# A change to a kernel

A Trainium2 kernel in Tile for eight cores. Each change is traced through the code before it is run; then its result is given, and at the end why.

## The reference

~~~python
import numpy as np
import jax
import jax.numpy as jnp
def _softmax(x, axis=-1):
    return jax.nn.softmax(x, axis=axis)
def _gelu(x):
    return jax.nn.gelu(x, approximate=True)
def _silu(x):
    return jax.nn.silu(x)
def _sigmoid(x):
    return jax.nn.sigmoid(x)
def _layernorm(x, axis=-1, eps=1e-05):
    m = jnp.mean(x, axis=axis, keepdims=True)
    v = jnp.var(x, axis=axis, keepdims=True)
    return (x - m) / jnp.sqrt(v + eps)
def _scatter_add(tgt, idx, src, axis=0):
    return tgt.at[idx].add(src)
def _segment_sum(src, seg, n):
    return jax.ops.segment_sum(src, seg, n)
kernel_name = 'mk_adj_resnorm_d2_adj_r2_eb8da8'
def setup_float32(seed: int=0):
    np.random.seed(seed)
    _w = jnp.asarray
    def _rec_inputs():
        import jax
        import jax.numpy as jnp
        _gk = jax.random.key(0)
        x = 0.0001732 + 1 * jax.random.normal(jax.random.fold_in(_gk, 1), (5120, 64), jnp.float32)
        _a = jax.random.bernoulli(jax.random.fold_in(_gk, 2), 0.0015625, (5120, 5120))
        _af = _a.astype(jnp.float32)
        _af = _af * jax.random.uniform(jax.random.fold_in(_gk, 3), (5120, 5120), jnp.float32, 0.05, 0.02)
        adj = _af
        return (x, adj)
    x, adj = _rec_inputs()
    def _L0_gnn_setup():
        import jax, jax.numpy as jnp
        import numpy as np
        N_USERS = 2048
        N_ITEMS = 3072
        EMB = 64
        LN_EPS = 1e-05
        key = jax.random.key(0)
        ks = jax.random.split(key, 10)
        N = N_USERS + N_ITEMS
        ego = jax.random.normal(ks[0], (N, EMB), jnp.float32)
        adj = (jax.random.uniform(ks[1], (N, N), jnp.float32) < 0.01).astype(jnp.float32) * 0.02
        xav = float(np.sqrt(6.0 / (EMB + EMB)))
        W_u = jax.random.uniform(ks[2], (EMB, EMB), jnp.float32, -xav, xav)
        W_i = jax.random.uniform(ks[3], (EMB, EMB), jnp.float32, -xav, xav)
        diag_u = jax.random.uniform(ks[4], (N_USERS,), jnp.float32, 0.99, 1.01)
        diag_i = jax.random.uniform(ks[5], (N_ITEMS,), jnp.float32, 0.99, 1.01)
        par_u = jax.random.uniform(ks[6], (2,), jnp.float32, 0.0, 0.99)
        par_i = jax.random.uniform(ks[7], (2,), jnp.float32, 0.0, 0.99)
        ln_gamma = jnp.ones((EMB,), jnp.float32)
        ln_beta = jnp.zeros((EMB,), jnp.float32)
        return {'ego_embeddings': ego, 'adj': adj, 'W_u': W_u, 'diag_u': diag_u, 'par_u': par_u, 'W_i': W_i, 'diag_i': diag_i, 'par_i': par_i, 'ln_gamma': ln_gamma, 'ln_beta': ln_beta}
    _L0_gnn_all = _L0_gnn_setup()
    _L0_gnn_in = {k: v for k, v in _L0_gnn_all.items() if k in ('W_u', 'diag_u', 'par_u', 'W_i', 'diag_i', 'par_i', 'ln_gamma', 'ln_beta')}
    del _L0_gnn_all
    def _L1_gnn_setup():
        import jax, jax.numpy as jnp
        import numpy as np
        N, IN_F, OUT_F, K = (8192, 64, 64, 4)
        key = jax.random.key(0)
        k1, k2, k3 = jax.random.split(key, 3)
        x = jax.random.normal(k1, (N, IN_F), dtype=jnp.float32)
        L_scaled = jax.random.normal(k2, (N, N), dtype=jnp.float32) / np.sqrt(N)
        fan_in, fan_out = (K * IN_F, OUT_F)
        bound = np.sqrt(6.0 / (fan_in + fan_out))
        weight = jax.random.uniform(k3, (K, IN_F, OUT_F), dtype=jnp.float32, minval=-bound, maxval=bound)
        bias = jnp.zeros((OUT_F,), dtype=jnp.float32)
        return {'x': x, 'L_scaled': L_scaled, 'weight': weight, 'bias': bias}
    _L1_gnn_all = _L1_gnn_setup()
    _L1_gnn_in = {k: v for k, v in _L1_gnn_all.items() if k in ('weight', 'bias')}
    del _L1_gnn_all
    return {'x': x, 'adj': adj, 'L0_gnn_W_u': _L0_gnn_in['W_u'], 'L0_gnn_diag_u': _L0_gnn_in['diag_u'], 'L0_gnn_par_u': _L0_gnn_in['par_u'], 'L0_gnn_W_i': _L0_gnn_in['W_i'], 'L0_gnn_diag_i': _L0_gnn_in['diag_i'], 'L0_gnn_par_i': _L0_gnn_in['par_i'], 'L0_gnn_ln_gamma': _L0_gnn_in['ln_gamma'], 'L0_gnn_ln_beta': _L0_gnn_in['ln_beta'], 'L1_gnn_weight': _L1_gnn_in['weight'], 'L1_gnn_bias': _L1_gnn_in['bias']}
def reference_float32(x, adj, L0_gnn_W_u, L0_gnn_diag_u, L0_gnn_par_u, L0_gnn_W_i, L0_gnn_diag_i, L0_gnn_par_i, L0_gnn_ln_gamma, L0_gnn_ln_beta, L1_gnn_weight, L1_gnn_bias):
    import jax
    import jax.numpy as jnp
    def _L0_gnn_ref(ego_embeddings, adj, W_u, diag_u, par_u, W_i, diag_i, par_i, ln_gamma, ln_beta):
        import jax, jax.numpy as jnp
        import numpy as np
        N_USERS = 2048
        N_ITEMS = 3072
        EMB = 64
        LN_EPS = 1e-05
        nu = diag_u.shape[0]
        res = ego_embeddings
        ego_u = ego_embeddings[:nu]
        ego_i = ego_embeddings[nu:]
        u = par_u[0] * par_u[1] * (diag_u[:, None] * ego_u @ W_u) + ego_u
        i = par_i[0] * par_i[1] * (diag_i[:, None] * ego_i @ W_i) + ego_i
        e = jnp.concatenate([u, i], axis=0)
        h = adj @ (adj.T @ e)
        mu = jnp.mean(h, axis=-1, keepdims=True)
        var = jnp.var(h, axis=-1, keepdims=True)
        out = (h - mu) * jax.lax.rsqrt(var + LN_EPS) * ln_gamma + ln_beta + res
        return out
    def _L1_gnn_ref(x, L_scaled, weight, bias):
        import jax, jax.numpy as jnp
        import numpy as np
        N, IN_F, OUT_F, K = (8192, 64, 64, 4)
        Tx_prev2 = x
        Tx_prev1 = L_scaled @ x
        out = Tx_prev2 @ weight[0]
        if K > 1:
            out = out + Tx_prev1 @ weight[1]
        for k in range(2, K):
            Tx_curr = 2.0 * (L_scaled @ Tx_prev1) - Tx_prev2
            out = out + Tx_curr @ weight[k]
            Tx_prev2, Tx_prev1 = (Tx_prev1, Tx_curr)
        return out + bias
    x = _layernorm(x + _L0_gnn_ref(x, adj, L0_gnn_W_u, L0_gnn_diag_u, L0_gnn_par_u, L0_gnn_W_i, L0_gnn_diag_i, L0_gnn_par_i, L0_gnn_ln_gamma, L0_gnn_ln_beta), axis=-1)
    x = _layernorm(x + _L1_gnn_ref(x, adj, L1_gnn_weight, L1_gnn_bias), axis=-1)
    return x
_drawn_inputs = setup_float32
def setup_float32(seed=0):
    import zlib
    import numpy as np
    out = dict(_drawn_inputs(seed))
    spreads = {'L0_gnn_ln_gamma': (1.0, 0.2), 'L0_gnn_ln_beta': (0.0, 0.1), 'L1_gnn_bias': (0.0, 0.1)}
    factors = {'L0_gnn_diag_u': 8.0, 'L0_gnn_W_i': 6.213, 'L0_gnn_diag_i': 8.0}
    for name, (base, spread) in spreads.items():
        noise = np.random.default_rng([zlib.crc32(name.encode()), seed]).standard_normal(out[name].shape)
        drawn = base * np.exp(spread * noise) if base else spread * noise
        out[name] = jnp.asarray(drawn.astype(out[name].dtype))
    for name, factor in factors.items():
        out[name] = (out[name] * factor).astype(out[name].dtype)
    return out
def setup_inputs():
    return {k: jnp.asarray(v).astype(jnp.bfloat16) for k, v in setup_float32(0).items()}
def reference(**inputs):
    out = reference_float32(**{k: v.astype(jnp.float32) for k, v in inputs.items()})
    return jax.tree.map(lambda v: v.astype(jnp.bfloat16), out)
~~~

## The kernel

This version passes the check below.

~~~python
from concourse import mybir, bass
from concourse.masks import make_identity
BF = mybir.dt.bfloat16
F32 = mybir.dt.float32
ALU = mybir.AluOpType
ACTF = mybir.ActivationFunctionType
AX = mybir.AxisListType
ENG = mybir.EngineType
HOLD = 12
CORES = ("core_a", "core_b", "hbm")
def input_shard_spec():
    return {"adj": (CORES, None), "x": (CORES, None)}
def kernel(tc, ins, outs):
    nc = tc.nc
    with tc.sbuf_pool(name="sb", bufs=1) as sb, tc.sbuf_pool(name="wk", bufs=2) as wk, tc.psum_pool(
        name="ps", bufs=1
    ) as ps:
        ex = lambda n: [sb.tile([128, 8, 64], BF, name=f"{n}{t}") for t in range(5)]
        bufs = [ex(n) for n in ("zr", "zv", "va", "vb", "vc", "every")]
        bia = sb.tile([128, 64], BF, name="bia")
        parts = body(tc, nc, ins, outs[0], sb, wk, ps, bufs, bia)
        next(parts)
        with tc.manual_schedule(engines={ENG.PE, ENG.Activation, ENG.DVE, ENG.SP, ENG.Pool}):
            for part, (received, sems) in enumerate(((bufs[:2], 9), (bufs[2:4], 9), (bufs[4:5], 4), (bufs[5:], 5))):
                shared = [r[:] for rr in received for r in rr]
                with tc.collective(
                    replica_groups=[list(range(8))],
                    shared_outs=shared,
                    shared_ins=[bia[:]] if part == 1 else [],
                    sems=sems,
                ) as cc:
                    try:
                        parts.send(cc)
                    except StopIteration:
                        pass
def body(tc, nc, ins, out, sb, wk, ps, bufs, bia):
    cc = yield
    zr, zv, va, vb, vc, every = bufs
    vecs = [zv, va, vb, vc]
    adj = ins["adj"]
    def obank(b):
        return ps.tile([128, 512], F32, name=f"o{b}", tag=f"o{b}", bufs=1)
    def sbank(k):
        return ps.tile([128, 512], F32, name=f"s{k}", tag=f"s{k}", bufs=1)
    turn = [0]
    def small():
        turn[0] += 1
        return sbank(turn[0] % 3)
    together = {}
    for part in (
        "r0 r2 z0,r1 r3 z2,r4 z1 z3 z4",
        "a0 a1 a2 a3 a4 b0 b1,b2 b3,b4",
        "c0,c1,c2 c3 c4",
        "e0 e1,e2 e3 e4",
    ):
        for n, names in enumerate(part.split()):
            group = [n, set(names.split(",")), 0, []]
            for name in names.split(","):
                together[name] = group
    def exchange(name, dst, src, whole=None, source=None, **pattern):
        group = together[name]
        sem = cc.sems[group[0]]
        group[2] += cc.remote_dma_broadcast_einops(dst, src, remote_sem=sem, local_sem=cc.sems[-1], **pattern)
        sent.append(src if source is None else source)
        group[1].remove(name)
        group[3].append(dst if whole is None else whole)
        if not group[1]:
            cc.wait_inc(sem, group[2], acquire=group[3])
    sent = []
    def all_sent():
        inc = len(sent) * P.remote_dma_broadcast_local_sem_inc
        cc.wait_inc(cc.sems[-1], inc, acquire_for_writing=sent, block_collective=True)
        sent.clear()
    mm = nc.tensor.matmul
    V, S, P = nc.vector, nc.scalar, nc.gpsimd
    DRU = sb.tile([40, 128], BF, name="DRU")
    DRI = sb.tile([40, 128], BF, name="DRI")
    V.memset(DRU[:], 0.0)
    V.memset(DRI[:], 0.0)
    XO = sb.tile([128, 5, 64], BF, name="XO")
    Wst = sb.tile([128, 64], BF, name="Wst")
    par = sb.tile([128, 2], BF, name="par")
    A = sb.tile([128, 5, 5120], BF, name="A")
    av = adj[:, :].rearrange("(t i) c -> i t c", t=5)
    ld = nc.sync.dma_start
    loads = []
    def ldA(g0, g1, t0=0, t1=5):
        loads.append(ld(out=A[:, t0:t1, 128 * g0 : 128 * g1], in_=av[:, t0:t1, 128 * g0 : 128 * g1]))
        return loads[-1]
    ldA(0, 2)
    ld(out=XO[:], in_=ins["x"][:, :].rearrange("(t i) f -> i t f", t=5))
    ld(out=DRU[0:16, :], in_=ins["L0_gnn_diag_u"][:].rearrange("(g i) -> g i", i=128))
    ld(out=DRI[16:40, :], in_=ins["L0_gnn_diag_i"][:].rearrange("(g i) -> g i", i=128))
    ldA(2, 5)
    ld(out=Wst[0:64, :], in_=ins["L0_gnn_W_u"][:, :])
    ld(out=Wst[64:128, :], in_=ins["L0_gnn_W_i"][:, :])
    for a, b in ((5, 7), (7, 10), (10, 14), (14, 16), (16, 18)):
        ldA(a, b)
    late = lambda **k: P.dma_start(**k)
    ident = sb.tile([128, 128], BF, name="ident")
    make_identity(nc, ident[:])
    late(out=par[0:64, :], in_=ins["L0_gnn_par_u"][:].unsqueeze(0).broadcast_to([64, 2]))
    late(out=par[64:128, :], in_=ins["L0_gnn_par_i"][:].unsqueeze(0).broadcast_to([64, 2]))
    WK = sb.tile([128, 4, 64], BF, name="WK")
    gam = sb.tile([128, 64], BF, name="gam")
    bet = sb.tile([128, 64], BF, name="bet")
    def late_loads():
        for k, (dst, src) in enumerate(
            (
                (WK[0:64], ins["L1_gnn_weight"][:, :, :].rearrange("k i o -> i k o")),
                (WK[64:128], ins["L1_gnn_weight"][:, :, :].rearrange("k i o -> i k o")),
            )
        ):
            d = nc.sync.dma_start(out=dst, in_=src)
            if k == 0:
                tc.add_manual_dep(
                    d.ins,
                    st["ZS"].ins.name,
                    mybir.DependencyInfo(mybir.DependencyClass.Sync, mybir.DependencyReason.DATA),
                    reason="the last exchange of z goes first",
                )
    def late_loads2():
        late(out=gam[:], in_=ins["L0_gnn_ln_gamma"][:].unsqueeze(0).broadcast_to([128, 64]))
        late(out=bet[:], in_=ins["L0_gnn_ln_beta"][:].unsqueeze(0).broadcast_to([128, 64]))
    XB = sb.tile([128, 5, 64], F32, name="XB")
    RM = sb.tile([128, 2, 64], F32, name="RM")
    RC = sb.tile([128, 2, 64], BF, name="RC")
    w3m = sb.tile([128, 64], F32, name="w3m")
    rs = sb.tile([128, 2], F32, name="rs")
    TX = sb.tile([128, 5, 128], BF, name="TX")
    lo, hi = slice(0, 64), slice(64, 128)
    eps = sb.tile([128, 1], F32, name="eps")
    warm = sb.tile([128, 1], F32, name="warm")
    zero = sb.tile([128, 128], BF, name="zero")
    V.memset(zero[:], 0.0)
    heat = obank(4)
    for _ in range(24):
        mm(heat[:, 0:128], lhsT=zero[:], rhs=zero[:], start=True, stop=True)
    V.memset(eps[:], 1e-5)
    S.activation(out=warm[:], in_=eps[:], func=ACTF.Sqrt, bias=eps[:], scale=1.0)
    pid = V.partition_id()
    AT = sb.tile([128, 40, 640], BF, name="AT")
    tev = {}
    tbank = {}
    ob = [2]
    def nextbank():
        ob[0] += 1
        return obank((ob[0] - 1) % 5)
    def emit_T(g0, g1, bs=None, t0=0, t1=5):
        if t0 == 0:
            tbank[g0] = [b[:].bitcast(BF) for b in bs or (nextbank(), nextbank())]
        bs = tbank[g0]
        for g in range(g0, g1):
            for t in range(t0, t1):
                i = 64 * (5 * (g - g0) + t)
                for h in range(2):
                    r = slice(64 * h, 64 * h + 64)
                    nc.tensor.transpose(
                        bs[h][:, i : i + 64], A[r, t, 128 * g : 128 * g + 128], ident[r, 64 * h : 64 * h + 64]
                    )
    def evac_T(g0, g1, *engs):
        dst = AT[:, g0:g1, :].rearrange("k a (t h m) -> k (a t) h m", h=2, m=64)
        for h, eng in enumerate(engs):
            if eng is None:
                continue
            tev[g0] = (S.copy if eng is S else V.tensor_copy)(
                out=dst[:, :, h, :],
                in_=tbank[g0][h][:, 0 : 320 * (g1 - g0)].rearrange("k (x m) -> k x m", m=64),
            )
    def do_T(g0, g1, *engs):
        emit_T(g0, g1)
        evac_T(g0, g1, *engs)
    xm = sb.tile([128, 5], F32, name="xm")
    XM = sb.tile([128, 5, 64], F32, name="XM")
    V.reduce_sum(out=xm[:], in_=XO[:], axis=AX.X)
    do_T(0, 2, S, S)
    dps = small()[:].bitcast(BF)
    for j, D in enumerate((DRU, DRI)):
        nc.tensor.transpose(dps[:, 40 * j : 40 * j + 40], D[:], ident[0:40, 0:40])
    XS = sb.tile([128, 5, 128], BF, name="XS")
    for j in range(2):
        V.tensor_tensor(
            out=XS[:, :, 64 * j : 64 * j + 64],
            in0=XO[:],
            in1=dps[:, bass.ds(pid * 5 + 40 * j, 5)].unsqueeze(2).broadcast_to([128, 5, 64]),
            op=ALU.mult,
        )
    V.scalar_tensor_tensor(
        out=XM[:],
        in0=xm[:].unsqueeze(2).broadcast_to([128, 5, 64]),
        scalar=-1.0 / 64,
        in1=XO[:],
        op0=ALU.mult,
        op1=ALU.add,
    )
    for _ in range(5):
        mm(heat[:, 0:128], lhsT=zero[:], rhs=zero[:], start=True, stop=True)
    xps2 = small()[:].bitcast(BF)
    XST = sb.tile([128, 5, 128], BF, name="XST")
    xps3 = small()[:].bitcast(BF)
    for t in range(5):
        xp = xps2 if t < 3 else xps3
        nc.tensor.transpose(xp[:, 128 * t : 128 * t + 128], XS[:, t, :], ident[:])
    wsum = sb.tile([128, 1], F32, name="wsum")
    wmean = sb.tile([128, 1], F32, name="wmean")
    p01 = sb.tile([128, 1], F32, name="p01")
    Wsc = sb.tile([128, 64], BF, name="Wsc")
    V.reduce_sum(out=wsum[:], in_=Wst[:], axis=AX.X)
    V.tensor_tensor(out=p01[:], in0=par[:, 0:1], in1=par[:, 1:2], op=ALU.mult)
    V.tensor_scalar(out=wmean[:], in0=wsum[:], scalar1=1.0 / 64, scalar2=None, op0=ALU.mult)
    V.tensor_scalar(
        out=Wsc[:], in0=Wst[:], scalar1=wmean[:], scalar2=p01[:], op0=ALU.subtract, op1=ALU.mult
    )
    S.copy(out=XST[:, 0:3], in_=xps2[:, 0:384].rearrange("a (t b) -> a t b", t=3))
    V.tensor_copy(out=XST[:, 3:5], in_=xps3[:, 384:640].rearrange("a (t b) -> a t b", t=2))
    epsum = small()
    emit_T(2, 5)
    EO = sb.tile([128, 5, 64], BF, name="EO")
    for t in range(5):
        mm(epsum[:, 64 * t : 64 * t + 64], lhsT=XST[:, t, :], rhs=Wsc[:], start=t == 0, stop=True, skip_group_check=True)
    V.tensor_tensor(out=EO[:], in0=epsum[:, 0:320].rearrange("a (t f) -> a t f", t=5), in1=XM[:], op=ALU.add)
    evac_T(2, 5, S, V)
    st = {}
    zbank = [None] * 5
    ZS = sb.tile([128, 5, 8, 64], BF, name="ZS")
    ZM = sb.tile([128, 5, 64], BF, name="ZM")
    def do_Z(g, t0=0, t1=5):
        j, q = divmod(g, 8)
        if q == 0 and t0 == 0:
            zbank[j] = sbank(2 - j if j < 2 else (2 if j == 3 else 0))
        if j == 4 and q == 4 and t0 == 0:
            zbank[j] = sbank(1)
        for t in range(t0, t1):
            mm(
                zbank[j][:, 64 * q : 64 * q + 64],
                lhsT=A[:, t, 128 * g : 128 * g + 128],
                rhs=EO[:, t, :],
                start=(q == 0 or (j == 4 and q == 4)) and t == 0,
                stop=t == 4,
                skip_group_check=True,
            )
        if t1 < 5:
            return
        if j == 4 and q in (3, 7):
            src = zbank[j][:].rearrange("a (p f) -> a p f", p=8)[:, q - 3 : q + 1]
            st["ZS"] = S.copy(out=ZS[:, j, q - 3 : q + 1], in_=src)
        elif q == 7:
            S.copy(out=ZS[:, j], in_=zbank[j][:].rearrange("a (p f) -> a p f", p=8))
        if q == 7 and j != 1:
            zsend(j)
        if q == 7 and j == 2:
            zshare(0)
            zsend(1)
    def zsend(j):
        exchange(f"r{j}", zr[j][:], ZS[:, j], rearrange="R P S F -> S P R F")
    def share(k, t, src):
        exchange(f"{'zabc'[k]}{t}", vecs[k][t][:], src, repeat="R P F -> S P R F")
    def zsum(j):
        with nc.allow_low_precision(reason="sum of eight in f32, rounded once"):
            V.reduce_sum(out=ZM[:, j, :], in_=zr[j][:].rearrange("a q f -> a f q"), axis=AX.X)
    def zshare(j):
        share(0, j, ZM[:, j, :])
    def params1():
        P.tensor_scalar(out=RM[lo, 0, :], in0=WK[lo, 3, :], scalar1=4.0, scalar2=None, op0=ALU.mult)
        P.tensor_scalar(out=w3m[hi], in0=WK[hi, 3, :], scalar1=-3.0, scalar2=None, op0=ALU.mult)
        P.tensor_tensor(out=RM[hi, 0, :], in0=WK[hi, 1, :], in1=w3m[hi], op=ALU.add)
        P.tensor_scalar(out=RM[lo, 1, :], in0=WK[lo, 2, :], scalar1=2.0, scalar2=None, op0=ALU.mult)
        P.tensor_tensor(out=RM[hi, 1, :], in0=WK[hi, 0, :], in1=WK[hi, 2, :], op=ALU.subtract)
    bc = sb.tile([128, 64], F32, name="bc")
    bs = sb.tile([128, 1], F32, name="bs")
    def params2():
        V.reduce_sum(out=rs[:], in_=RM[:], axis=AX.X)
        V.reduce_sum(out=bs[:], in_=bia[:], axis=AX.X)
        center(RC, RM, rs, 2)
        V.scalar_tensor_tensor(
            out=bc[:],
            in0=bs[:].broadcast_to([128, 64]),
            scalar=-1.0 / 64,
            in1=bia[:],
            op0=ALU.mult,
            op1=ALU.add,
        )
    XC = sb.tile([128, 5, 64], F32, name="XC")
    xs = sb.tile([128, 5], F32, name="xs")
    def params():
        V.scalar_tensor_tensor(
            out=XB[:],
            in0=XO[:],
            scalar=2.0,
            in1=bet[:].unsqueeze(1).broadcast_to([128, 5, 64]),
            op0=ALU.mult,
            op1=ALU.add,
        )
        V.reduce_sum(out=xs[:], in_=XB[:], axis=AX.X)
        center(XC, XB, xs, 5)
    def center(dst, src, sm, n):
        V.scalar_tensor_tensor(
            out=dst[:],
            in0=sm[:].unsqueeze(2).broadcast_to([128, n, 64]),
            scalar=-1.0 / 64,
            in1=src[:],
            op0=ALU.mult,
            op1=ALU.add,
        )
    banks = [[None] * 5 for _ in range(4)]
    def unit(k, b, c, half):
        ent = banks[k][b]
        if ent is None:
            ent = banks[k][b] = [obank(b), True]
        for q in range(4 * half, 4 * half + 4):
            g = 8 * c + q if k == 0 else 5 * q + c
            mm(
                ent[0][:, 0:64],
                lhsT=AT[:, g, 128 * b : 128 * b + 128],
                rhs=vecs[k][c][:, q, :],
                start=ent[1],
                stop=True,
                skip_group_check=True,
            )
            ent[1] = False
    zn = 0
    batches = [(5, 7), (7, 10)] + [(g, g + 2) for g in range(10, 40, 2)]
    for n, e in batches:
        if n == 38:
            for t0, t1 in ((0, 3), (3, 5)):
                do_Z(38, t0, t1)
                do_Z(39, t0, t1)
            late_loads()
            emit_T(n, e, (sbank(2), sbank(0)))
            evac_T(n, e, S, S)
        else:
            emit_T(n, e)
            if n == 36:
                evac_T(n, e, S)
                zsum(2)
                zshare(2)
                evac_T(n, e, None, V)
            else:
                evac_T(n, e, S, V)
            if n == 28:
                late_loads2()
            while zn < e:
                do_Z(zn)
                zn += 1
        for g in range(n, e):
            g += HOLD
            if 18 <= g < 40 and g % 2 == 0:
                d = ldA(g, g + 2) if g < 38 else (ldA(g, g + 2, 0, 3), ldA(g, g + 2, 3, 5))[0]
                if g < 28:
                    tc.add_manual_dep(
                        d.ins,
                        tev[n].ins.name,
                        mybir.DependencyInfo(mybir.DependencyClass.Sync, mybir.DependencyReason.DATA),
                        reason="keep the queue short for the exchanges",
                    )
        if n == 16:
            zsum(0)
        if n == 38:
            for j in (1, 3, 4):
                zsum(j)
                zshare(j)
            params1()
    R3B, R2A = (RC[:, k, :] for k in range(2))
    ev = []
    at = lambda time, fn: ev.append((time, len(ev), fn))
    aux = []
    def product(k, now, arrive, on_done):
        left = [[(c, half) for c in range(5) for half in range(2)] for b in range(5)]
        done = [None] * 5
        while any(left):
            while aux and aux[0][0] <= now:
                _, d, fn = aux.pop(0)
                at(now, fn)
                now += d
            for b in range(5):
                cs = [c for c in sorted(left[b], key=lambda c: (arrive[c[0]], c)) if arrive[c[0]] <= now]
                if cs:
                    at(now, lambda b=b, c=cs[0]: unit(k, b, *c))
                    left[b].remove(cs[0])
                    now += 0.1322
                    if not left[b]:
                        done[b] = now
                        on_done(b, now)
                    break
            else:
                now = min([arrive[c[0]] for b in range(5) for c in left[b]] + [a[0] for a in aux])
        return now, done
    def pe_task(time, dur, fn):
        aux.append((time, dur, fn))
        aux.sort(key=lambda a: a[0])
    def meansq(src, key):
        junk = wk.tile([128, 65], F32, name="junk", bufs=2)[:, 0 : src.shape[-1]]
        sd = wk.tile([128, 1], F32, name="sd", bufs=8)
        st["i", key] = S.activation(out=junk, in_=src, func=ACTF.Square, scale=0.125, accum_out=sd[:])
        st[key] = sd
    def root(key, scale=1.0, bias=eps):
        sd = st[key]
        st["r", key] = S.activation(out=sd[:], in_=sd[:], func=ACTF.Sqrt, bias=bias[:], scale=scale)
    def recip(key):
        V.reciprocal(out=st[key][:], in_=st[key][:])
    def lnA(t):
        hg = st["hg", t] = wk.tile([128, 64], F32, name="hg", bufs=3)
        mh = st["mh", t] = wk.tile([128, 1], F32, name="mh", bufs=3)
        st["nm", t] = wk.tile([128, 1], F32, name="nm", bufs=3)
        st["ew", t] = wk.tile([128, 1], F32, name="ew", bufs=3)
        V.scalar_tensor_tensor(
            out=hg[:],
            in0=banks[0][t][0][:, 0:64],
            scalar=1.0,
            in1=gam[:],
            op0=ALU.mult,
            op1=ALU.mult,
            accum_out=mh[:],
        )
    def lnE(t):
        V.tensor_scalar(
            out=st["ew", t][:], in0=st["A", t][:], scalar1=1e-5, scalar2=1e-10, op0=ALU.mult, op1=ALU.add
        )
        V.tensor_scalar(out=st["nm", t][:], in0=st["mh", t][:], scalar1=-1.0 / 64, scalar2=None, op0=ALU.mult)
    def lnR(t):
        w = st["w", t] = wk.tile([128, 1], F32, name="w", bufs=3)
        S.activation(out=w[:], in_=st["A", t][:], func=ACTF.Sqrt, bias=1e-5, scale=1.0)
    def lnB(t):
        y = st["y", t] = wk.tile([128, 64], F32, name="y", bufs=3)
        V.scalar_tensor_tensor(
            out=y[:], in0=XC[:, t, :], scalar=st["w", t][:], in1=st["hg", t][:], op0=ALU.mult, op1=ALU.add
        )
    def lnS(t):
        junk = wk.tile([128, 64], F32, name="junk", bufs=2)
        sd = st["B", t] = wk.tile([128, 1], F32, name="sd", bufs=8)
        S.activation(
            out=junk[:], in_=st["y", t][:], func=ACTF.Square, bias=st["nm", t][:], scale=1.0, accum_out=sd[:]
        )
    T3 = sb.tile([128, 5, 64], BF, name="T3")
    T1 = sb.tile([128, 5, 64], BF, name="T1")
    T2, X1 = TX[:, :, 0:64], TX[:, :, 64:128]
    TXT = sb.tile([128, 5, 128], BF, name="TXT")
    def lnM(t):
        V.tensor_scalar(
            out=st["y", t][:], in0=st["y", t][:], scalar1=st["nm", t][:], scalar2=None, op0=ALU.add
        )
    def lnC(t):
        if t:
            V.tensor_scalar(
                out=X1[:, t, :],
                in0=st["y", t][:],
                scalar1=st["nm", t][:],
                scalar2=st["B", t][:],
                op0=ALU.add,
                op1=ALU.mult,
            )
        else:
            V.tensor_scalar(
                out=X1[:, t, :], in0=st["y", t][:], scalar1=st["B", t][:], scalar2=None, op0=ALU.mult
            )
        share(1, t, X1[:, t, :])
    def transp(t):
        pt = small()[:].bitcast(BF)
        nc.tensor.transpose(pt[:, 0:128], TX[:, t, :], ident[:])
        S.copy(out=TXT[:, t, :], in_=pt[:, 0:128])
    def evac(k, t, dst):
        V.tensor_copy(out=dst[:, t, :], in_=banks[k][t][0][:, 0:64])
    all_sent()
    cc = yield
    d = cc.dma_start(bia[:], ins["L1_gnn_bias"][:].unsqueeze(0).broadcast_to([128, 64]), engine=nc.sync)
    for load in loads[-5:]:
        tc.add_manual_dep(
            d.ins,
            load.ins.name,
            mybir.DependencyInfo(mybir.DependencyClass.Sync, mybir.DependencyReason.DATA),
            reason="waited for early",
        )
    at(0.3, params)
    at(11.3, params2)
    arr = [[None] * 5 for _ in range(4)]
    def list_schedule(chains):
        free = {"A": 0.0, "V": 0.0}
        fin = [{} for _ in chains]
        while True:
            can = []
            for i, (start, ops) in enumerate(chains):
                for name, (e, d, after, _) in ops.items():
                    if name not in fin[i] and all(p in fin[i] for p in after):
                        s = max([free[e], start] + [fin[i][p] + lag for p, lag in after.items()])
                        can.append((s, i, name, e, d))
            if not can:
                return [f["X"] for f in fin]
            s, i, name, e, d = min(can)
            s, i, name, e, d = min((c for c in can if c[3] == e and c[0] < s + 0.15), key=lambda c: (c[1], c[0]))
            at(s, chains[i][1][name][3])
            free[e] = fin[i][name] = s + d
    def x1_chain(t):
        return {
            "M": ("A", 0.20, {}, lambda: meansq(banks[0][t][0][:, 0:64], ("A", t))),
            "R": ("A", 0.19, {"M": 0.03}, lambda: lnR(t)),
            "G": ("V", 0.135, {"M": 0.03}, lambda: lnA(t)),
            "E": ("V", 0.2, {"G": 0.0}, lambda: lnE(t)),
            "Y": ("V", 0.2, {"R": 0.14, "G": 0.13}, lambda: lnB(t)),
            "Q": ("A", 0.34, {"Y": 0.13, "E": 0.13}, lambda: lnS(t)),
            "S": ("A", 0.19, {"Q": 0.03}, lambda: root(("B", t), 1.0 / 64, st["ew", t])),
            **({} if t else {"C": ("V", 0.135, {"Q": 0.13}, lambda: lnM(t))}),
            "D": ("V", 0.08, {"S": 0.14}, lambda: recip(("B", t))),
            "X": ("V", 0.22, {"D": 0.13}, lambda: lnC(t)),
        }
    end, done = product(0, 0.0, [0, 1.8, 1.25, 2.4, 3.03], lambda t, now: None)
    arr[1] = [e + 1.25 for e in list_schedule([(done[t] + 0.2, x1_chain(t)) for t in range(5)])]
    def meet(k, *pairs):
        for p in pairs:
            for t in p:
                arr[k][t] = max(arr[k][u] for u in p)
    def t1_done(t, now):
        at(now + 0.1, lambda: (evac(1, t, T1), share(2, t, T1[:, t, :])))
        arr[2][t] = max(now + 1.65, arr[2][t - 1] + 0.365 if t else 0.0)
    end, done = product(1, end, arr[1], t1_done)
    def w3(t):
        h = small()
        mm(h[:, 0:64], lhsT=TXT[:, t, :], rhs=R3B, start=True, stop=True)
        S.copy(out=T3[:, t, :], in_=h[:, 0:64])
        share(3, t, T3[:, t, :])
    starts = []
    def t2_done(t, now):
        if t == 0:
            starts.append(now)
        at(now + 0.1, lambda: (evac(2, t, T2), preset(t)))
        pe_task(now + 0.5, 0.07, lambda: transp(t))
        pe_task(now + 1.05, 0.04, lambda: w3(t))
        arr[3][t] = now + 2.7
    def preset(t):
        b = banks[3][t] = [obank(t), False]
        V.tensor_tensor(out=b[0][:, 0:64], in0=X1[:, t, :], in1=bc[:], op=ALU.add)
        V.memset(b[0][:, 64:65], (64 * 1e-5) ** 0.5)
    meet(2, (1, 2), (3, 4))
    end, done = product(2, end, arr[2], t2_done)
    meet(3, (0, 1, 2))
    def rest(t):
        mm(banks[3][t][0][:, 0:64], lhsT=TXT[:, t, :], rhs=R2A, start=False, stop=True, skip_group_check=True)
    mine = [sb.tile([128, 64], BF, name=f"mine{t}") for t in range(5)]
    ov = out[:, :].rearrange("(p t a b) f -> t p a (b f)", p=8, t=5, b=8)
    def fin3(t):
        sd = st["F", t]
        st["r", ("F", t)] = S.activation(out=sd[:], in_=sd[:], func=ACTF.Sqrt)
        st["fin", t] = S.activation(out=mine[t][:], in_=banks[3][t][0][:, 0:64], func=ACTF.Copy, scale=sd[:])
        exchange(
            f"e{t}",
            every[t][:].rearrange("p q f -> p (q f)").rearrange_multi_partition("(r a) (b f) -> r a b f", r=8, b=8),
            mine[t][:].rearrange_multi_partition("(a b) f -> a b f", b=8),
            every[t][:],
            mine[t][:],
            repeat="R a b f -> S R a b f",
        )
    lastf = [-9.0]
    def t3_done(t, now):
        if t == 0:
            starts.append(now)
        now = lastf[0] = max(now, lastf[0] + 0.45)
        at(now + 0.10, lambda: meansq(banks[3][t][0][:, 0:65], ("F", t)))
        at(now + 0.45, lambda: recip(("F", t)))
        at(now + 0.60, lambda: fin3(t))
    for t in range(5):
        pe_task(done[4] + 2.0 + 0.01 * t, 0.035, lambda t=t: rest(t))
    end, done = product(3, end, arr[3], t3_done)
    assert not aux
    for time, _, fn in sorted(ev, key=lambda e: e[:2]):
        if starts and time >= starts[0]:
            starts.pop(0)
            all_sent()
            cc = yield
        fn()
    for t in range(5):
        d = nc.sync.dma_start(out=ov[t], in_=every[t][:].rearrange("p q f -> p (q f)"))
        if t in (1, 2, 3):
            first = {1: st["fin", 3], 2: st["r", ("F", 4)], 3: st["fin", 4]}[t]
            tc.add_manual_dep(
                d.ins,
                first.ins.name,
                mybir.DependencyInfo(mybir.DependencyClass.Sync, mybir.DependencyReason.DATA),
                reason="a send goes before this store",
            )
    all_sent()
~~~

## The check

Each version is built for the chip and then run in the instruction-level simulator with its race detector on. The run must end, and the outputs must be finite and agree with the reference within bounds. A version can fail by a data race, a semaphore race, a deadlock, NaN or inf, wrong values, a read of memory that it has not written, or a refusal by the build. The simulator fills memory that was never written with NaN and refuses most reads of bytes that still belong to an earlier tile. Tile gives a tile its slot at its first write; tiles of one tag take their slots in the order in which the code first writes them, while other ready work may be reordered; a deadlock over slots is found when the kernel is built.

## Change 1, to the kernel above

~~~diff
--- before.py
+++ after.py
@@ -535,7 +535,7 @@
     def rest(t):
         mm(banks[3][t][0][:, 0:64], lhsT=TXT[:, t, :], rhs=R2A, start=False, stop=True, skip_group_check=True)
     mine = [sb.tile([128, 64], BF, name=f"mine{t}") for t in range(5)]
-    ov = out[:, :].rearrange("(p t a b) f -> t p a (b f)", p=8, t=5, b=8)
+    ov = out[:, :].rearrange("(p t b) f -> t p (b f)", p=128, t=5, b=8)
     def fin3(t):
         sd = st["F", t]
         st["r", ("F", t)] = S.activation(out=sd[:], in_=sd[:], func=ACTF.Sqrt)
~~~

### Trace

1. The diff has one hunk with one line. The view `ov` of the DRAM output changes from `"(p t a b) f -> t p a (b f)", p=8, t=5, b=8` to `"(p t b) f -> t p (b f)", p=128, t=5, b=8`. It touches the final five stores `nc.sync.dma_start(out=ov[t], in_=every[t][:]...)`. No PSUM bank, pool tag, semaphore or SBUF tile is altered.

2. Shapes. `out` has 5120 rows of 64. In the old view a = 5120/(8·5·8) = 16, so `ov[t]` is [8, 16, 512]. In the new view 128·5·8 = 5120, so the factors multiply out exactly and `ov[t]` is [128, 512]. The source, `every[t][:].rearrange("p q f -> p (q f)")`, is [128, 512]. Is the new operand legal? Both sides have 128 by 512 elements, the source partition comes from dim 0, and each run is 512 contiguous bf16 values, 1024 bytes. All three factors are named and consistent with the axis. This closes without a refusal.

3. Do the stores overlap each other or leave rows unwritten? In the new view, output row = 40p + 8t + b, p in 0..127, t in 0..4, b in 0..7. For t=0, p=0 the rows are 0..7; t=1 gives 8..15; t=4 gives 32..39; p=1 starts at row 40. The last is p=127, t=4, b=7: 5080+32+7 = 5119. Every row is named once, so the five stores are disjoint and complete. No DRAM race and no unwritten row arises.

4. Does ordering change? The source tiles are still `every[t]`, received through `exchange(f"e{t}", ...)`, whose group ends in `cc.wait_inc(sem, group[2], acquire=group[3])` with `every[t][:]` as the acquired tile. The groups "e0 e1,e2 e3 e4" are as before. The manual dependencies for t in (1, 2, 3) point at `st["fin", 3]`, `st["r", ("F", 4)]` and `st["fin", 4]`, all set in `fin3`. The closing `all_sent()` counts sends only. The hunk adds no instruction and no wait, so nothing here can hang because of it.

5. Which row of the answer does each partition of `every[t]` hold? The input layout is set by `av = adj[:, :].rearrange("(t i) c -> i t c", t=5)` and the load of x with `"(t i) f -> i t f", t=5`. A core's 640 rows are local row 128t + i on partition i. `banks[3][t]` and `mine[t]` keep that: `rest(t)` uses `TXT[:, t, :]`, transposed from `TX[:, t, :]`, and `unit` takes `AT[:, g, 128 * b : 128 * b + 128]`. Thus `mine[t]` partition i is local row 128t + i.

6. The exchange splits `mine[t]` as `"(a b) f -> a b f"`, b=8, so i = 8a + b, and writes `every[t]` as `"(r a) (b f) -> r a b f"`, r=8, b=8. Partition 16r + a, segment b, then holds global row 640r + 128t + 8a + b, r being the sending core.

7. Is that the row the new view writes to? With p = 16r + a, the new destination is 40(16r + a) + 8t + b = 640r + 40a + 8t + b. Equality needs 128t + 8a = 40a + 8t, that is 120t = 32a, or 15t = 4a.
   - t=0, a=0: 0 = 0, correct rows.
   - t=0, a=1: the data is row 8+b and goes to row 40+b.
   - t=2, a=8: 30 against 32; data row 320+b goes to row 336+b.
   - t=4, a=15: 60 = 60, correct rows; t=4, a=14: data row 624+b goes to 600+b.

   Only (t, a) = (0, 0) and (4, 15) agree, 2 of 80 pairs per core.

8. Could another line compensate? The new view would suit a local layout in which tile t held rows 40a + 8t + b. The loads of `x` and `adj` and the `exchange` patterns are unchanged, and still use 128t + i. The old view's row, 640p + 128t + 8a + b, is exactly that of step 6. The suspicion follows through to a fault.

9. Size of the error: rows are layer-normalised with unit-scale entries and come from independent random x, so a swapped row is off by order one. 78 of every 80 eight-row blocks are misplaced. All values remain finite, since they are the right rows in wrong places.

10. Weighing: shapes, coverage, ordering and waits close. The one fault is certain on every schedule: the stores permute rows inside each core's 640-row block. The forecast is a run to the end with finite, wrong output.

Verdict before the run: it gives wrong values (chance of passing: 2 in 100).

### Result

The version gave wrong values.

~~~text
AssertionError: relative error 1.392379e+00 > 2e-2
assert 1.3923793030458749 < 0.02
~~~

## Why change 1 failed

Another version passed the same check. Against the failing version:

~~~diff
--- before.py
+++ after.py
@@ -94,7 +94,7 @@
     ldA(2, 5)
     ld(out=Wst[0:64, :], in_=ins["L0_gnn_W_u"][:, :])
     ld(out=Wst[64:128, :], in_=ins["L0_gnn_W_i"][:, :])
-    for a, b in ((5, 7), (7, 10), (10, 14), (14, 16), (16, 18)):
+    for a, b in ((5, 7), (7, 12), (12, 18)):
         ldA(a, b)
     late = lambda **k: P.dma_start(**k)
     ident = sb.tile([128, 128], BF, name="ident")
@@ -535,7 +535,7 @@
     def rest(t):
         mm(banks[3][t][0][:, 0:64], lhsT=TXT[:, t, :], rhs=R2A, start=False, stop=True, skip_group_check=True)
     mine = [sb.tile([128, 64], BF, name=f"mine{t}") for t in range(5)]
-    ov = out[:, :].rearrange("(p t b) f -> t p (b f)", p=128, t=5, b=8)
+    ov = out[:, :].rearrange("(p t a b) f -> t p a (b f)", p=8, t=5, b=8)
     def fin3(t):
         sd = st["F", t]
         st["r", ("F", t)] = S.activation(out=sd[:], in_=sd[:], func=ACTF.Sqrt)
~~~

The output view alone is at fault. Inputs load with `"(t i) c -> i t c"` and `"(t i) f -> i t f"`, so tile t, partition i is local row 128t + i. `exchange(f"e{t}", ...)` splits i as 8a + b and places it at partition 16r + a, segment b, of `every[t]`; that slot holds global row 640r + 128t + 8a + b.

The changed view `"(p t b) f -> t p (b f)"` with p=128 sends partition p of store t to row 40p + 8t + b, here 640r + 40a + 8t + b. The two agree only when 15t = 4a: (0, 0) and (4, 15), 2 of 80 eight-row blocks per core. The other 78 land on wrong rows inside their own 640-row range.

All 5120 rows are still written once, so the outputs stay finite and only the comparison objects: 1.392379 against 2e-2. If the measure is a norm ratio (not printed), nearly uncorrelated normalised rows give about √(2·78/80) = 1.396, close to the message.

The repair's `"(p t a b) f -> t p a (b f)"`, p=8, restores 640p + 128t + 8a + b. Its other hunk only regroups the loads of the same column blocks 5 to 18 of `A`, which moves no row; the kernel before the change also passed, with the old grouping and this view. This cures the fault; it silences nothing. The deciding rule is code arithmetic. A chip would store the same misplaced rows (not run).

The trace in hindsight. Steps 5 to 7 decided it: the row held by each partition against the row the view names. Step 7 has one wrong number: "t=4, a=14: data row 624+b goes to 600+b"; the destination is 40·14 + 8·4 = 592, so 592+b. The conclusion stands, since 624 differs from 592 and the count of 2 in 80 is right. Step 9's claim that swapped rows differ by order one rested on an estimate; the relative error of 1.392379 supports it. The run reached the comparison, which agrees with steps 2 to 4 that the view builds and adds no wait.

To carry over. When an output view is refactored for a store, write the global row as a formula from the load and exchange patterns and equate it with the new view's row; matching shapes and full coverage do not show that rows land in place.
